# A change to a kernel

A Trainium2 kernel in raw Bass. Each change is traced through the code before it is run; then its result is given, and at the end why.

## The inputs

The reference program's inputs, by name, type and shape:

~~~text
L0_attn_x: float32 [8, 256, 128]
L0_attn_W_w: float32 [3072, 128]
L0_attn_W_b: float32 [3072]
L0_attn_out_w: float32 [128, 1024]
L0_attn_out_b: float32 [128]
L0_ffn_weight: float32 [128, 128]
L1_attn_in_proj_w: float32 [4, 512, 128]
L1_attn_conv_w: float32 [4, 256, 1, 4]
L1_attn_conv_b: float32 [4, 256]
L1_attn_x_proj_w: float32 [4, 40, 256]
L1_attn_dt_proj_w: float32 [4, 256, 8]
L1_attn_dt_proj_b: float32 [4, 256]
L1_attn_A_log: float32 [4, 256, 16]
L1_attn_D_skip: float32 [4, 256]
L1_attn_out_proj_w: float32 [4, 128, 256]
L1_attn_ln_w: float32 [4, 128]
L1_attn_ln_b: float32 [4, 128]
L1_attn_fnorm_w: float32 [128]
L1_attn_fnorm_b: float32 [128]
L1_ffn_router_w: float32 [16, 128]
L1_ffn_router_bias: float32 [16]
L1_ffn_up_proj: float32 [16, 128, 64]
L1_ffn_gate_proj: float32 [16, 128, 64]
L1_ffn_down_proj: float32 [16, 64, 128]
L1_ffn_sh_gate: float32 [128, 128]
L1_ffn_sh_up: float32 [128, 128]
L1_ffn_sh_down: float32 [128, 128]
L2_attn_wq_lin: float32 [128, 128]
L2_attn_bq_lin: float32 [128]
L2_attn_wk_lin: float32 [128, 128]
L2_attn_bk_lin: float32 [128]
L2_attn_wv_lin: float32 [128, 128]
L2_attn_bv_lin: float32 [128]
L2_attn_wq_loc: float32 [128, 128]
L2_attn_bq_loc: float32 [128]
L2_attn_wk_loc: float32 [128, 128]
L2_attn_bk_loc: float32 [128]
L2_attn_wv_loc: float32 [128, 128]
L2_attn_bv_loc: float32 [128]
L2_attn_wo: float32 [128, 128]
L2_attn_bo: float32 [128]
L2_attn_wg1: float32 [384, 128]
L2_attn_bg1: float32 [128]
L2_attn_wg2: float32 [128, 128]
L2_attn_bg2: float32 [128]
L2_attn_rel_bias: float32 [129, 16]
L2_attn_ln_g: float32 [128]
L2_attn_ln_b: float32 [128]
L2_ffn_router_w: float32 [128, 16]
L2_ffn_router_b: float32 [16]
L2_ffn_w1: float32 [16, 128, 256]
L2_ffn_b1: float32 [16, 256]
L2_ffn_w2: float32 [16, 256, 128]
L2_ffn_b2: float32 [16, 128]
L3_attn_Wqg: float32 [128, 1280]
L3_attn_Wkv: float32 [128, 1280]
L3_attn_Wout: float32 [1024, 128]
L3_ffn_qweights: int32 [6, 128, 128]
L3_ffn_scales: float32 [6, 128, 8]
L3_ffn_biases: float32 [6, 128]
L3_ffn_lora_a: float32 [6, 32, 128]
L3_ffn_lora_b: float32 [6, 128, 32]
L3_ffn_ln_gamma: float32 [3, 128]
L3_ffn_ln_beta: float32 [3, 128]
~~~

## The kernel

This version passes the check below. Parts that the changes do not touch are left out, as marked.

~~~python
from contextlib import ExitStack
import numpy as np
import concourse.bass as bass
from concourse import mybir
F32 = mybir.dt.float32
BF16 = mybir.dt.bfloat16
I32 = mybir.dt.int32
U32 = mybir.dt.uint32
ALU = mybir.AluOpType
ACT = mybir.ActivationFunctionType
AX_X = mybir.AxisListType.X
P = 128
B, S = 8, 256
TS = S // P
W = TS * P
# ... lines 16 to 20 left out
        taps=1024, inx=256, inz=256, cb=2, xp=208, dtw=256, dtb=2, alog=32, dsk=2,
        outw=256, lnw=1, lnb=1).items()},
# ... lines 23 to 40 left out
def make_sems(K, stage, names):
    sems = [K.sem_scope.enter_context(K.nc.semaphore(f"{stage}_{n}")) for n in names.split()]
    K.live_sems += sems
    return sems
def clear_sems(K):
    with K.nc.Block() as block:
        @block.sync
        def _(sp):
            for sem in K.live_sems:
                sp.sem_clear(sem)
    K.live_sems = []
    K.sem_scope.close()
def field(K, pack, name):
    at, n = pack_offset(pack, name)
    return K.pack[pack][:, at:at + n]
def chain(eng, sem):
    count = [0]
    eng.sem_clear(sem)
    def link(ins):
        count[0] += 1
        ins.then_inc(sem, 1)
        eng.wait_ge(sem, count[0])
    return link
class Norm:
    def __init__(self, K, stage):
        self.stats, self.rstd, self.xn, self.xt, self.pool = make_sems(
            K, stage, "ln_stats ln_rstd ln_xn ln_transposed ln_pool_chain")
        sb = K.sb
        self.bn = sb(f"{stage}_ln_bn", [P, TS, 6])
        self.mv = sb(f"{stage}_ln_mv", [P, TS, 2])
        self.rs = sb(f"{stage}_ln_rs", [P, TS])
        self.out = sb(f"{stage}_ln_xn", [P, W])
def norm_vector(K, N, dve, link, src, n, before=None):
    for j in range(TS):
        i = dve.bn_stats(N.bn[:, j, :], src(j))
    link(i)
    for j in range(TS):
        i = dve.bn_aggr(N.mv[:, j, :], N.bn[:, j, :])
    i.then_inc(N.stats, 1)
    dve.wait_ge(N.rstd, n + 1)
    for j in range(TS):
        i = dve.tensor_scalar(N.out[:, j * P:(j + 1) * P], src(j), N.mv[:, j, 0:1], N.rs[:, j:j + 1],
                              ALU.subtract, ALU.mult)
    i.then_inc(N.xn, 1)
def norm_pool(K, N, pool, n):
    pool.wait_ge(N.stats, n + 1)
    pool.sem_inc(N.pool, 1)
    pool.tensor_scalar(N.rs[:, :], N.mv[:, :, 1], EPS, None, ALU.add).then_inc(N.pool, 1)
    pool.wait_ge(N.pool, 2 * (n + 1))
    pool.tensor_tensor(N.rs[:, :], N.rs[:, :], K.neg_half[:, 0:TS], ALU.pow).then_inc(N.rstd, 1)
def norm_tensor(K, N, pe, n, dst):
    pe.wait_ge(N.xn, n + 1)
    for j in range(TS):
        i = pe.transpose(dst[:, j * P:(j + 1) * P], N.out[:, j * P:(j + 1) * P], K.ident[:, :])
    i.then_inc(N.xt, 1)
def stage_signed_ffn(K, tag):
    nc = K.nc
    with ExitStack() as scope:
        K.scope = scope
        N = Norm(K, tag)
# ... lines 101 to 103 left out
        link_s, xnt_ready, prod, done = make_sems(K, tag, "dve_chain xnt_ready product_ready seq_done")
# ... lines 105 to 137 left out
def stage_softmax_attention(K, tag):
# ... lines 139 to 141 left out
    with ExitStack() as scope:
        K.scope = scope
        sb = K.sb
        N = Norm(K, tag)
# ... lines 146 to 307 left out
        sb = K.sb
# ... lines 309 to 323 left out
        self.rest = sb(f"{stage}_comb_rest", [E, W])
        self.mid = sb(f"{stage}_comb_mid", [E, W], BF16)
        self.part = sb(f"{stage}_comb_parts", [PARTS, W], BF16)
# ... lines 327 to 373 left out
def stage_gated_experts(K, tag):
    nc = K.nc
    G = E // 2
    with ExitStack() as scope:
        K.scope = scope
        sb = K.sb
        N = Norm(K, tag)
        R = Router(K, tag, 2)
# ... lines 382 to 385 left out
        (link_s, xnt_ready, gu_ps, silu_ready, c_ps, gated_ready, hid_ready, y_ps, done, down_done, zeroed) = make_sems(
            K, tag, "dve_chain xnt_ready gate_up_product silu_ready comb_product gated_ready hidden_ready "
                    "y_product seq_done down_issued parts_zeroed")
# ... lines 389 to 394 left out
        with nc.Block() as block:
# ... lines 396 to 445 left out
            def _(pe):
                pe.wait_ge(K.consts_ready, K.N_CONST)
                pe.wait_ge(K.loaded["m1"], 16)
                with pe.Fori(0, B) as s:
# ... lines 450 to 459 left out
                    def spread(n):
                        g = ORDER[n]
                        if n >= 3:
                            pe.wait_ge(hid_ready, s * NG + n - 1)
                        pe.matmul(K.ps[4 + n % 2][:, 0:W], K.sel64[:, 2 * g * 64:(2 * g + 2) * 64],
                                  R.part[:, :], start=True, stop=True).then_inc(c_ps, 1)
# ... lines 466 to 469 left out
                    for n in range(NG):
# ... lines 471 to 479 left out
                        if n == NG - 1:
                            pe.wait_ge(down_done, s * NG + NG)
                            pe.sem_inc(y_ps, 1)
def stage_gelu_experts(K, tag):
    nc = K.nc
    with ExitStack() as scope:
        K.scope = scope
        sb = K.sb
        N = Norm(K, tag)
        R = Router(K, tag, 4)
# ... lines 490 to 492 left out
        (link_s, xnt_ready, h_ps, gelu_ready, c_ps, hid_ready, y_ps, done, down_done) = make_sems(
# ... lines 494 to 497 left out
        with nc.Block() as block:
            K.start_loads(block, tag)
            @block.vector
            def _(dve):
                dve.sem_inc(done, 1)
# ... lines 503 to 506 left out
                with dve.Fori(0, B) as s:
                    link = chain(dve, link_s)
                    norm_vector(K, N, dve, link, lambda j: K.x[:, bass.ds(s * W + j * P, P)], s)
                    dve.wait_ge(N.xt, s + 1)
# ... lines 511 to 513 left out
                    for e in range(E):
                        dve.wait_ge(gelu_ready, s * E + e + 1)
                        dve.wait_ge(c_ps, s * E + e + 1)
# ... lines 517 to 526 left out
                    i.then_inc(done, 1)
# ... lines 528 to 532 left out
            def _(act):
                act.wait_ge(K.loaded["m2"], 16)
                with act.Fori(0, B) as s:
                    route_scalar(K, R, act, s)
                    for e in range(E):
# ... lines 538 to 540 left out
                        for c in range(2):
                            i = act.activation(gelu[:, e % 2, c, :], K.ps[2 + e % 2][:, c * W:(c + 1) * W], ACT.Gelu,
                                               bias=b1[:, 2 * e + c:2 * e + c + 1])
                        i.then_inc(gelu_ready, 1)
            @block.tensor
            def _(pe):
                pe.wait_ge(K.consts_ready, K.N_CONST)
                pe.wait_ge(K.loaded["m2"], 16)
                with pe.Fori(0, B) as s:
                    norm_tensor(K, N, pe, s, K.ps[0])
                    pe.wait_ge(xnt_ready, s + 1)
                    pe.wait_ge(done, s + 1)
# ... lines 553 to 561 left out
                    def spread(e):
                        if e >= 2:
                            pe.wait_ge(hid_ready, s * E + e - 1)
                        pe.matmul(K.ps[4 + e % 2][:, 0:W], K.sel[0:PARTS, e * P:(e + 1) * P], R.part[:, :],
                                  start=True, stop=True).then_inc(c_ps, 1)
# ... lines 567 to 573 left out
                    spread(0)
                    spread(1)
                    for e in range(E):
                        pe.wait_ge(hid_ready, s * E + e + 1)
                        if e + 2 < E:
                            hidden(e + 2)
                            spread(e + 2)
                        for c in range(2):
                            for j in range(TS):
                                i = pe.matmul(K.ps[6 + j][:, 0:P], hid[:, e % 3, c, j * P:(j + 1) * P],
                                              w2[:, (2 * e + c) * P:(2 * e + c + 1) * P],
                                              start=False, stop=(e == E - 1 and c == 1))
                        i.then_inc(down_done, 1)
                    pe.wait_ge(down_done, s * E + E)
                    pe.sem_inc(y_ps, 1)
def stage_state_space(K, tag):
# ... lines 590 to 595 stand in the diff
        xm = sb(f"{tag}_xm", [P, B * W])
        aneg = sb(f"{tag}_a_neg", [P, L, C * NS])
        xpad = sb(f"{tag}_xn_padded", [P, KC - 1 + S])
        xc = sb(f"{tag}_conv", [P, 2, C, S])
        zs = sb(f"{tag}_gate", [P, 2, C, S])
        dt = sb(f"{tag}_dt", [P, 2, C, S])
        du = sb(f"{tag}_dt_u", [P, 2, C, S])
        part = sb(f"{tag}_bc_parts", [96, 2, S], BF16)
# ... lines 604 to 619 stand in the diff
        dve_s, exp_s, fold_s = make_sems(K, f"{tag}_in", "dve_chain a_exp folded")
        with nc.Block() as block:
            K.start_loads(block, tag)
            @block.vector
# ... lines 624 to 629 stand in the diff
                        i = dve.bn_stats(N0.bn[:, j, :], K.x[:, bass.ds(s * W + j * P, P)])
                    link(i)
                    for j in range(TS):
                        i = dve.bn_aggr(N0.mv[:, j, :], N0.bn[:, j, :])
                    i.then_inc(N0.stats, 1)
                    dve.wait_ge(N0.rstd, s + 1)
                    for j in range(TS):
                        dve.tensor_scalar(xm[:, bass.ds(s * W + j * P, P)], K.x[:, bass.ds(s * W + j * P, P)],
                                          N0.mv[:, j, 0:1], N0.rs[:, j:j + 1], ALU.subtract, ALU.mult)
                dve.wait_ge(exp_s, L)
                dve.tensor_scalar(aneg[:, :, :], aneg[:, :, :], -1.0, None, ALU.mult)
            @block.gpsimd
            def _(pool):
                with pool.Fori(0, B) as s:
                    norm_pool(K, N0, pool, s)
                pool.wait_ge(K.loaded["mb"], 16)
                for l in range(L):
                    taps, inx = field(K, "mb", f"taps{l}"), field(K, "mb", f"inx{l}")
                    for k in range(KC):
                        t = taps[:, k * 256:(k + 1) * 256]
                        pool.tensor_tensor(t, t, inx, ALU.mult).then_inc(fold_s, 1)
            @block.scalar
            def _(act):
                act.wait_ge(K.loaded["mb"], 16)
# ... lines 654 to 895 stand in the diff
    G, KW = 4, 160
    KEY0 = (0, S - KW)
    BAND0 = (HALF, 0)
    BW = P + 2 * HALF
    SCALE = float(np.float32(1.0 / np.sqrt(DH)))
    with ExitStack() as scope:
        K.scope = scope
        sb = K.sb
        N = Norm(K, f"{tag}_a")
        M = Norm(K, f"{tag}_b")
        ht = sb(f"{tag}_ht", [P, W])
        band = field(K, "a2", "band").rearrange("p (h j) -> p h j", h=H)
# ... lines 908 to 920 left out
        vw = sb(f"{tag}_v_window", [P, TS, P])
# ... lines 922 to 936 left out
        (dve_s, masked, ht_ready, ql_ps, qmin_ready, qexp_ready, kv_ps, kmin_ready, kexp_ready, kl_ready, kvs_ps,
         kvs_ready, lin_ps, lin_ready, qk_ps, qk_ready, v_ps, v_ready, sc_ps, max_ready, exp_ready, pt_ps, pt_ready,
         o_ps, win_ready, wint_ps, wint_ready, g1_ps, g1_ready, g2_ps, gate_ready, ot_ready, y_ps, done,
         hold) = make_sems(
            K, tag, "dve_chain band_masked ht_ready ql_product qmin_ready qexp_ready kv_product kmin_ready "
# ... lines 942 to 951 left out
        with nc.Block() as block:
            K.start_loads(block, tag)
            @block.vector
            def _(dve):
                dve.sem_inc(done, 1)
# ... lines 957 to 960 left out
                with dve.Fori(0, B) as s:
                    link = chain(dve, dve_s)
                    norm_vector(K, N, dve, link, lambda j: K.x[:, bass.ds(s * W + j * P, P)], s)
                    dve.wait_ge(N.xn, s + 1)
# ... lines 965 to 987 left out
                    dve.tensor_tensor(vtail[:, :], K.ps[7][0:HALF, 2 * P:3 * P], f("bvc")[0:HALF, :],
                                      ALU.add).then_inc(v_ready, 1)
                    for i in range(STEPS):
                        if i < H:
# ... lines 992 to 994 left out
                            dve.sem_inc(hold, 1)
# ... lines 996 to 1000 left out
                            dve.tensor_scalar(nmx[:, i, :], mx[:, i, :], -1.0, None, ALU.mult).then_inc(max_ready, 1)
# ... lines 1002 to 1004 left out
                        if i == 8:
# ... lines 1006 to 1008 left out
                            dve.tensor_tensor(lint[:, :], K.ps[0][:, 0:S], dinv[:, :], ALU.mult).then_inc(lin_ready, 1)
# ... lines 1010 to 1021 left out
                    dve.wait_ge(gate_ready, s + 1)
                    link(dve.tensor_tensor(gd[:, :], gate[:, :], diff[:, :], ALU.mult))
                    dve.tensor_tensor(ot[:, :], gd[:, :], wint[:, :], ALU.add).then_inc(ot_ready, 1)
                    xs = K.x[:, bass.ds(s * W, W)]
# ... lines 1026 to 1031 left out
                    dve.tensor_tensor(xs, K.ps[0][:, 0:W], xs, ALU.add).then_inc(done, 1)
# ... lines 1033 to 1044 left out
            def _(act):
                act.wait_ge(K.loaded["a2"], 16)
                with act.Fori(0, B) as s:
# ... lines 1048 to 1053 left out
                    for i in range(STEPS):
                        if i < H:
# ... lines 1056 to 1058 left out
                            for t in range(TS):
                                k = act.activation(pr[:, i % 3, t, :], sc[:, i % 2, t, :], ACT.Exp,
                                                   bias=nmx[:, i, t:t + 1], accum_out=rsum[:, t, i:i + 1])
# ... lines 1062 to 1155 left out
def stage_quantised_ffn(K, tag):
    nc = K.nc
    NB, U = 3, 4
    with ExitStack() as scope:
        K.scope = scope
        sb = K.sb
        w = sb(f"{tag}_w", [P, 6 * P])
        bn = sb(f"{tag}_bn", [P, U, TS, 6])
        mv = sb(f"{tag}_mv", [P, U, TS, 2])
        rs = sb(f"{tag}_rs", [P, U, TS])
# ... lines 1166 to 1176 left out
        bias = f("bias")
        NL = (NB + 1) * U
        with nc.Block() as block:
            K.start_loads(block, tag)
            @block.vector
            def _(dve):
# ... lines 1183 to 1186 left out
                link(dve.tensor_tensor(w[:, :], w[:, :], f("scale"), ALU.mult))
# ... lines 1188 to 1190 left out
                with dve.Fori(0, B // U) as s:
# ... lines 1192 to 1204 left out
                    xt = lambda u: lambda j: K.x[:, bass.ds((s * U + u) * W + j * P, P)]
# ... lines 1206 to 1229 left out
                    for u in range(U):
                        dve.wait_ge(h_ready, s * NL + NB * U + u + 1)
                        xs = K.x[:, bass.ds((s * U + u) * W, W)]
# ... lines 1233 to 1258 left out
            def _(act):
                act.wait_ge(K.loaded["f3"], 16)
                with act.Fori(0, B // U) as s:
                    for b in range(NB):
# ... lines 1263 to 1266 left out
                        for u in range(U):
                            act.wait_ge(ynt_ps, e + u + 1)
                            act.activation(gt[:, u, :], K.ps[4 + u % 2][:, 0:W], ACT.Gelu, bias=f("bet")[:, b:b + 1],
                                           scale=f("gam")[:, b:b + 1]).then_inc(gt_ready, 1)
# ... lines 1271 to 1314 left out
def stage_squared_relu_attention(K, tag):
# ... lines 1316 to 1319 left out
    with ExitStack() as scope:
        K.scope = scope
        sb = K.sb
        N = Norm(K, tag)
# ... lines 1324 to 1548 left out
    K = Core()
    K.nc = nc
# ... lines 1551 to 1554 left out
        K.sem_scope = ctx.enter_context(ExitStack())
        K.live_sems = []
        K.scope = ctx
        K.sb = lambda name, shape, dt=F32: K.scope.enter_context(nc.sbuf_tensor(name, shape, dt))
        K.ps = [ctx.enter_context(nc.psum_tensor(f"bank{i}", [P, 512], F32)) for i in range(8)]
        K.x = K.sb("x", [P, B * W])
        K.ident = K.sb("identity", [P, P])
        K.neg_half = K.sb("neg_half", [P, 8])
        K.neg_one = K.sb("neg_one", [P, 1])
        K.ones = K.sb("ones", [P, P])
        K.quad = K.sb("quadrant_ones", [P, 4])
        K.iota16 = K.sb("iota16", [P, E])
        K.sel64 = K.sb("select_64", [PARTS, E * 64], BF16)
        K.sel = K.sb("select", [96, 32 * P], BF16)
        K.qw = K.sb("qweights", [P, 6 * P], I32)
# ... lines 1570 to 1574 left out
        K.pack = {p: region[REGION[p]] for p in used}
        K.loaded = {p: ctx.enter_context(nc.semaphore(f"loaded_{p}")) for p in used}
        K.loaded_x, K.loaded_q, K.consts_ready, K.const_chain, K.stored = (
            ctx.enter_context(nc.semaphore(n)) for n in
            ("loaded_x", "loaded_q", "consts_ready", "const_chain", "stored"))
        K.N_CONST = 1
# ... lines 1581 to 1587 left out
        K.start_loads = start_loads
# ... lines 1589 to 1600 left out
                def link(ins):
                    nonlocal n
                    n += 1
                    ins.then_inc(K.const_chain, 1)
                    pool.wait_ge(K.const_chain, n)
# ... lines 1606 to 1656 left out
    mb = {}
# ... lines 1658 to 1660 left out
        xp = np.concatenate([bc, bc, bc, a["x_proj_w"][:8].T], axis=1)
        dtw = np.zeros((P, 256), np.float32)
# ... lines 1663 to 1708 left out
~~~

## The check

Each version is built for the chip and then run in the instruction-level simulator with its race detector on. The run must end, and the outputs must be finite and agree with the reference within bounds. A version can fail by a data race, a semaphore race, a deadlock, NaN or inf, wrong values, a read of memory that it has not written, or a refusal by the build. The simulator fills memory that was never written with NaN and refuses most reads of bytes that still belong to an earlier tile. The race detector takes semaphore waits and drains, with what follows from them, as order. Queue order serves between TensorE's matmuls and transposes, except in the row-tile case below; on another engine it does not order a compute instruction's write after an earlier compute instruction's read, whatever the distance. It also counts as data races, when nothing orders them, two engines on one PSUM bank and 32-partition quadrant, reads included; two matmuls from different row tiles of one tiling mode into one bank and quadrant; and two Pool instructions in which different Q7 cores both read or both write the same 16 partitions, the cores being counted from each operand's start partition. A wait on an engine's compute instruction covers its earlier compute instructions. Most reads of SBUF or PSUM bytes last written under another tensor's name are refused, padding included.

## Change 1, to the kernel above

~~~diff
--- before.py
+++ after.py
@@ -590,6 +590,7 @@
     nc = K.nc
     L, NS, KC = 4, 16, 4
     C = 2
+    R = 4
     with ExitStack() as scope:
         K.scope = scope
         sb = K.sb
@@ -604,16 +605,17 @@
         rest = sb(f"{tag}_bc_rest", [96, S])
         mid = sb(f"{tag}_bc_mid", [96, S], BF16)
         dtr = sb(f"{tag}_dt_rank", [P, S])
-        v = sb(f"{tag}_dt_raw", [P, C, S])
+        v = sb(f"{tag}_dt_positive", [P, C, S])
         va = sb(f"{tag}_dt_abs", [P, C, S])
         ve = sb(f"{tag}_dt_exp", [P, C, S])
         vl = sb(f"{tag}_dt_ln", [P, C, S])
         vu = sb(f"{tag}_dt_one_plus", [P, C, S])
-        da = sb(f"{tag}_decay", [P, 3, C, S])
-        csb = sb(f"{tag}_c_spread", [P, 3, S])
-        dbu = sb(f"{tag}_dbu", [P, 2, C, S])
-        h = sb(f"{tag}_state", [P, 3, C, S])
-        hc = sb(f"{tag}_state_c", [P, 3, C, S])
+        vw = sb(f"{tag}_dt_correction", [P, C, S])
+        da = sb(f"{tag}_decay", [P, R, C, S])
+        csb = sb(f"{tag}_c_spread", [P, R, S])
+        dbu = sb(f"{tag}_dbu", [P, R, C, S])
+        h = sb(f"{tag}_state", [P, R, C, S])
+        hc = sb(f"{tag}_state_c", [P, R, C, S])
         yf = sb(f"{tag}_y", [P, C, S])
         yg = sb(f"{tag}_y_gated", [P, C, S])
         N0 = Norm(K, f"{tag}_in")
@@ -624,6 +626,7 @@
             def _(dve):
                 link = chain(dve, dve_s)
                 link(dve.memset(xpad[:, :], 0.0))
+                link(dve.memset(da[:, :, 1, 0:1], 0.0))
                 with dve.Fori(0, B) as s:
                     link = chain(dve, dve_s)
                     for j in range(TS):
@@ -654,242 +657,286 @@
                 for l in range(L):
                     act.activation(aneg[:, l, :], field(K, "mb", f"alog{l}"), ACT.Exp).then_inc(exp_s, 1)
         clear_sems(K)
-        for l in range(L):
-            state_space_layer(K, f"{tag}{l}", l, dict(locals()))
-            clear_sems(K)
+        state_space_layers(K, tag, dict(locals()))
+        clear_sems(K)
         add_s, = make_sems(K, tag, "added")
         with nc.Block() as block:
             @block.vector
             def _(dve):
                 dve.tensor_tensor(K.x[:, :], K.x[:, :], xm[:, :], ALU.add).then_inc(add_s, 1)
                 dve.wait_ge(add_s, 1)
-def state_space_layer(K, tag, l, m):
+AT = dict(dve_stats=0, dve_norm=1, pool_rstd=0, pe_in=0, act_in=1, pe_conv0=1, pe_conv1=2, pe_gate=3, act_conv=5,
+          act_gate=6, pe_bc=4, act_bc=7, dve_bc=7, pe_dt=6, act_exp=9, act_ln=10, dve_ln=10, pool_dt=11,
+          dve_y=2, pe_out=1, dve_add=5)
+def state_space_layers(K, tag, m):
     nc = K.nc
-    NS, KC, C = m["NS"], m["KC"], m["C"]
-    (xm, aneg, xpad, xc, zs, dt, du, part, rest, mid, dtr, v, va, ve, vl, vu, da, csb, dbu, h, hc, yf, yg) = (
-        m[n] for n in "xm aneg xpad xc zs dt du part rest mid dtr v va ve vl vu da csb dbu h hc yf yg".split())
-    f = lambda n: field(K, "mb", f"{n}{l}")
+    L, NS, KC, C, R = m["L"], m["NS"], m["KC"], m["C"], m["R"]
+    (xm, aneg, xpad, xc, zs, dt, du, part, rest, mid, dtr, v, va, ve, vl, vu, vw, da, csb, dbu, h, hc, yf, yg) = (
+        m[n] for n in "xm aneg xpad xc zs dt du part rest mid dtr v va ve vl vu vw da csb dbu h hc yf yg".split())
+    flat = lambda a: a.rearrange("p c t -> p (c t)")
+    halves = lambda a: a.unsqueeze(1).broadcast_to([P, C, S])
     with ExitStack() as scope:
         K.scope = scope
         N = Norm(K, tag)
-        (dve_s, act_s, pool_s, xn_ready, xin_ps, z_ps, xc_ready, z_ready, bc_ps, part_ready, dtr_ready, dt_ps,
-         v_ready, ln_ready, dt_ready, du_ready, b_ps, c_ps, c_ready, da_ready, h_ready, hc_ready, sum_done,
-         yg_ready, out_ps, done, b_used, pool_hold, states_done) = make_sems(
-            K, tag, "dve_chain act_chain pool_chain xn_ready conv_product gate_product conv_ready gate_ready "
-                    "bc_product parts_ready dt_rank_ready dt_product dt_raw_ready ln_ready dt_ready dtu_ready "
-                    "b_spread c_spread c_ready decay_ready state_ready state_c_ready sum_issued y_gated_ready "
-                    "out_product seq_done b_used pool_hold states_done")
-        AT_NORM, AT_IN, AT_SILU, AT_BC, AT_DT, AT_LN, AT_DU = 0, 2, 4, 6, 8, 9, 11
-        def over_sequences(eng, prepare, main):
-            prepare(0, 0, range(NS))
-            with eng.Fori(0, B - 2, 2) as s:
-                for q in range(2):
-                    main(s + q, q, True)
-            main(B - 2, 0, True)
-            main(B - 1, 1, False)
+        (dve_s, act_s, xn_ready, xin_ps, z_ps, xc_ready, z_ready, bc_ps, part_ready, dtr_ready, dt_ps,
+         vu_ready, ln_ready, vw_ready, dt_ready, du_ready, b_ps, c_ps, c_ready, da_ready, h_ready, hc_ready, sum_done,
+         yg_ready, out_ps, done, b_used) = make_sems(
+            K, tag, "dve_chain act_chain xn_ready conv_product gate_product conv_ready gate_ready "
+                    "bc_product parts_ready dt_rank_ready dt_product one_plus_ready ln_ready correction_ready dt_ready "
+                    "dtu_ready b_spread c_spread c_ready decay_ready state_ready state_c_ready sum_issued "
+                    "y_gated_ready out_product unit_done b_used")
+        f = lambda l, n: field(K, "mb", f"{n}{l}")
+        def over_units(eng, main):
+            for l in range(L):
+                main(l, 0, 0, (l - 1, B - 1) if l > 0 else None, (l, 1))
+                with eng.Fori(0, (B - 2) // 2) as pair:
+                    for d in (1, 2):
+                        main(l, pair * 2 + d, d % 2, (l, pair * 2 + (d - 1)), (l, pair * 2 + (d + 1)))
+                main(l, B - 1, 1, (l, B - 2), (l + 1, 0) if l + 1 < L else None)
         with nc.Block() as block:
             @block.vector
             def _(dve):
-                dve.sem_inc(done, 1)
-                def prepare(s, q, places):
-                    for n in places:
-                        if n == AT_NORM:
-                            link = chain(dve, dve_s)
-                            norm_vector(K, N, dve, link, lambda j: xm[:, bass.ds(s * W + j * P, P)], s)
-                        if n == AT_BC:
-                            link = chain(dve, dve_s)
-                            dve.wait_ge(bc_ps, s + 1)
-                            link(dve.tensor_copy(part[:, q, :], K.ps[0][0:96, 0:S]))
-                            link(dve.tensor_tensor(rest[:, :], K.ps[0][0:96, 0:S], part[:, q, :], ALU.subtract))
-                            link(dve.tensor_copy(mid[:, :], rest[:, :]))
-                            dve.tensor_copy(part[32:64, q, :], mid[32:64, :]).then_inc(part_ready, 1)
-                            dve.tensor_tensor(part[64:96, q, :], rest[64:96, :], mid[64:96, :],
-                                              ALU.subtract).then_inc(part_ready, 1)
-                def main(s, q, nxt):
-                    dve.wait_ge(du_ready, s + 1)
+                dve.sem_inc(b_used, 2)
+                dve.sem_inc(h_ready, R)
+                dve.sem_inc(done, 2)
+                def prepare(l, s, q, n):
+                    u = s + l * B
+                    xs = lambda j: xm[:, bass.ds(s * W + j * P, P)]
+                    if n == AT["dve_stats"]:
+                        link = chain(dve, dve_s)
+                        if l > 0:
+                            dve.wait_ge(done, u - B + 3)
+                        for j in range(TS):
+                            i = dve.bn_stats(N.bn[:, j, :], xs(j))
+                        link(i)
+                        for j in range(TS):
+                            i = dve.bn_aggr(N.mv[:, j, :], N.bn[:, j, :])
+                        i.then_inc(N.stats, 1)
+                    if n == AT["dve_norm"]:
+                        dve.wait_ge(N.rstd, u + 1)
+                        for j in range(TS):
+                            i = dve.tensor_scalar(N.out[:, j * P:(j + 1) * P], xs(j), N.mv[:, j, 0:1],
+                                                  N.rs[:, j:j + 1], ALU.subtract, ALU.mult)
+                        i.then_inc(N.xn, 1)
+                    if n == AT["dve_bc"]:
+                        link = chain(dve, dve_s)
+                        dve.wait_ge(bc_ps, u + 1)
+                        link(dve.tensor_copy(part[:, q, :], K.ps[0][0:96, 0:S]))
+                        link(dve.tensor_tensor(rest[:, :], K.ps[0][0:96, 0:S], part[:, q, :], ALU.subtract))
+                        link(dve.tensor_copy(mid[:, :], rest[:, :]))
+                        dve.tensor_copy(part[32:64, q, :], mid[32:64, :]).then_inc(part_ready, 1)
+                        dve.tensor_tensor(part[64:96, q, :], rest[64:96, :], mid[64:96, :],
+                                          ALU.subtract).then_inc(part_ready, 1)
+                    if n == AT["dve_ln"]:
+                        link = chain(dve, dve_s)
+                        dve.wait_ge(vu_ready, u + 1)
+                        link(dve.scalar_tensor_tensor(vw[:, :, :], vu[:, :, :], -1.0, ve[:, :, :], ALU.add,
+                                                      ALU.subtract))
+                        dve.tensor_tensor(vw[:, :, :], vw[:, :, :], v[:, :, :], ALU.subtract).then_inc(vw_ready, 1)
+                def end(l, s, q, n):
+                    u = s + l * B
+                    if n == AT["dve_y"]:
+                        link = chain(dve, dve_s)
+                        dve.wait_ge(sum_done, (u + 1) * NS + R)
+                        for c in range(C):
+                            i = dve.scalar_tensor_tensor(yf[:, c, :], xc[:, q, c, :], f(l, "dsk")[:, c:c + 1],
+                                                         K.ps[6 + q][:, c * S:(c + 1) * S], ALU.mult, ALU.add)
+                        link(i)
+                        dve.tensor_tensor(yg[:, :, :], yf[:, :, :], zs[:, q, :, :], ALU.mult).then_inc(yg_ready, 1)
+                    if n == AT["dve_add"]:
+                        dve.wait_ge(out_ps, u + 1)
+                        xs = xm[:, bass.ds(s * W, W)]
+                        dve.tensor_tensor(xs, K.ps[6 + q][:, 0:W], xs, ALU.add).then_inc(done, 1)
+                def input_term(g, q, n):
+                    dve.wait_ge(h_ready, g + 1)
+                    dve.wait_ge(b_ps, g + 1)
+                    dve.tensor_tensor(dbu[:, n % R, :, :], du[:, q, :, :], halves(K.ps[2 + n % 2][:, 0:S]),
+                                      ALU.mult).then_inc(b_used, 1)
+                def main(l, s, q, last, nxt):
+                    u = s + l * B
                     for n in range(NS):
-                        dve.wait_ge(b_ps, s * NS + n + 1)
-                        for c in range(C):
-                            i = dve.tensor_tensor(dbu[:, n % 2, c, :], du[:, q, c, :], K.ps[2 + n % 2][:, 0:S],
-                                                  ALU.mult)
-                        i.then_inc(b_used, 1)
-                        for c in range(C):
-                            dve.wait_ge(da_ready, (s * NS + n) * C + c + 1)
-                            if c == 0:
-                                dve.wait_ge(b_used, s * NS + n + 1)
-                                if n == 0:
-                                    dve.wait_ge(states_done, s + 1)
-                                if n >= 3:
-                                    dve.wait_ge(hc_ready, (s * NS + n - 2) * C)
-                            dve.tensor_tensor_scan(h[:, n % 3, c, :], da[:, n % 3, c, :], dbu[:, n % 2, c, :],
-                                                   0.0, ALU.mult, ALU.add).then_inc(h_ready, 1)
+                        g = u * NS + n
+                        if n + 1 < NS:
+                            input_term(g + 1, q, n + 1)
+                        elif nxt:
+                            dve.wait_ge(du_ready, u + 2)
+                            input_term(g + 1, 1 - q, 0)
+                        dve.wait_ge(b_used, g + 3)
+                        dve.wait_ge(hc_ready, g + 1)
+                        dve.wait_ge(da_ready, g + 1)
+                        dve.tensor_tensor_scan(flat(h[:, n % R, :, :]), flat(da[:, n % R, :, :]),
+                                               flat(dbu[:, n % R, :, :]), 0.0, ALU.mult,
+                                               ALU.add).then_inc(h_ready, 1)
+                        if last:
+                            end(*last, 1 - q, n)
                         if nxt:
-                            prepare(s + 1, 1 - q, [n])
-                    link = chain(dve, dve_s)
-                    dve.wait_ge(sum_done, (s + 1) * NS)
-                    for c in range(C):
-                        i = dve.scalar_tensor_tensor(yf[:, c, :], xc[:, q, c, :], f("dsk")[:, c:c + 1],
-                                                     K.ps[6 + c][:, 0:S], ALU.mult, ALU.add)
-                    link(i)
-                    dve.tensor_tensor(yg[:, :, :], yf[:, :, :], zs[:, q, :, :], ALU.mult).then_inc(yg_ready, 1)
-                    dve.wait_ge(out_ps, s + 1)
-                    xs = xm[:, bass.ds(s * W, W)]
-                    dve.tensor_tensor(xs, K.ps[0][:, 0:W], xs, ALU.add).then_inc(done, 1)
-                dve.sem_inc(states_done, 1)
-                over_sequences(dve, prepare, main)
+                            prepare(*nxt, 1 - q, n)
+                for n in range(NS):
+                    prepare(0, 0, 0, n)
+                dve.wait_ge(du_ready, 1)
+                input_term(0, 0, 0)
+                over_units(dve, main)
+                for n in range(NS):
+                    end(L - 1, B - 1, 1, n)
             @block.gpsimd
             def _(pool):
-                def prepare(s, q, places):
-                    for n in places:
-                        if n == AT_NORM:
-                            norm_pool(K, N, pool, s)
-                        if n == AT_DU:
-                            pool.wait_ge(ln_ready, s + 1)
-                            pool.sem_inc(pool_hold, 1)
-                            pool.sem_clear(pool_s)
-                            pool.tensor_tensor(vu[:, :, :], va[:, :, :], ve[:, :, :], ALU.subtract).then_inc(pool_s, 1)
-                            pool.wait_ge(pool_s, 1)
-                            pool.tensor_tensor(vl[:, :, :], vl[:, :, :], vu[:, :, :], ALU.subtract).then_inc(pool_s, 1)
-                            pool.wait_ge(pool_s, 2)
-                            pool.tensor_tensor(dt[:, q, :, :], v[:, :, :], vl[:, :, :], ALU.add).then_inc(dt_ready, 1)
-                            pool.wait_ge(dt_ready, s + 1)
-                            pool.tensor_tensor(du[:, q, :, :], dt[:, q, :, :], xc[:, q, :, :], ALU.mult).then_inc(du_ready, 1)
-                def main(s, q, nxt):
+                pool.sem_inc(hc_ready, R)
+                def prepare(l, s, q, n):
+                    u = s + l * B
+                    if n == AT["pool_rstd"]:
+                        norm_pool(K, N, pool, u)
+                    if n == AT["pool_dt"]:
+                        pool.wait_ge(ln_ready, u + 1)
+                        pool.wait_ge(vw_ready, u + 1)
+                        pool.tensor_tensor(dt[:, q, :, :], vl[:, :, :], vw[:, :, :],
+                                           ALU.subtract).then_inc(dt_ready, 1)
+                        pool.wait_ge(dt_ready, u + 1)
+                        pool.tensor_tensor(du[:, q, :, :], dt[:, q, :, :], xc[:, q, :, :], ALU.mult).then_inc(du_ready, 1)
+                def main(l, s, q, last, nxt):
                     for n in range(NS):
-                        pool.wait_ge(c_ready, s * NS + n + 1)
-                        if n == 0:
-                            pool.wait_ge(states_done, s + 1)
-                        if n >= 3:
-                            pool.wait_ge(sum_done, s * NS + n - 2)
-                        for c in range(C):
-                            pool.wait_ge(h_ready, (s * NS + n) * C + c + 1)
-                            pool.tensor_tensor(hc[:, n % 3, c, :], h[:, n % 3, c, :], csb[:, n % 3, :],
-                                               ALU.mult).then_inc(hc_ready, 1)
+                        g = (s + l * B) * NS + n
+                        pool.wait_ge(c_ready, g + 3)
+                        pool.wait_ge(sum_done, g + 1)
+                        pool.wait_ge(h_ready, g + 1 + R)
+                        pool.tensor_tensor(hc[:, n % R, :, :], h[:, n % R, :, :], halves(csb[:, n % R, :]),
+                                           ALU.mult).then_inc(hc_ready, 1)
                         if nxt:
-                            prepare(s + 1, 1 - q, [n])
-                over_sequences(pool, prepare, main)
+                            prepare(*nxt, 1 - q, n)
+                for n in range(NS):
+                    prepare(0, 0, 0, n)
+                over_units(pool, main)
             @block.scalar
             def _(act):
-                def prepare(s, q, places):
-                    for n in places:
-                        if n == AT_IN:
-                            act.wait_ge(N.xt, s + 1)
-                            act.activation(xpad[:, KC - 1:KC - 1 + S], K.ps[0][:, 0:S], ACT.Identity,
-                                           bias=f("lnb"), scale=f("lnw")).then_inc(xn_ready, 1)
-                        if n == AT_SILU:
-                            act.wait_ge(xin_ps, s + 1)
-                            for c in range(C):
-                                i = act.activation(xc[:, q, c, :], K.ps[0][:, c * S:(c + 1) * S], ACT.Silu,
-                                                   bias=f("cb")[:, c:c + 1])
-                            i.then_inc(xc_ready, 1)
-                            act.wait_ge(z_ps, s + 1)
-                            act.activation(zs[:, q, :, :].rearrange("p c t -> p (c t)"), K.ps[1][:, :],
-                                           ACT.Silu).then_inc(z_ready, 1)
-                        if n == AT_BC:
-                            act.wait_ge(bc_ps, s + 1)
-                            act.activation(dtr[96:104, :], K.ps[0][96:104, 0:S], ACT.Copy).then_inc(dtr_ready, 1)
-                        if n == AT_LN:
-                            act.sem_clear(act_s)
-                            act.wait_ge(dt_ps, s + 1)
-                            for c in range(C):
-                                i = act.activation(v[:, c, :], K.ps[1][:, c * S:(c + 1) * S], ACT.Identity,
-                                                   bias=f("dtb")[:, c:c + 1])
-                            i.then_inc(v_ready, 1)
-                            act.wait_ge(v_ready, s + 1)
-                            act.activation(va[:, :, :], v[:, :, :], ACT.Abs).then_inc(act_s, 1)
-                            act.wait_ge(act_s, 1)
-                            act.activation(ve[:, :, :], va[:, :, :], ACT.Exp, scale=-1.0).then_inc(act_s, 1)
-                            act.wait_ge(act_s, 2)
-                            act.activation(vu[:, :, :], ve[:, :, :], ACT.Identity, bias=K.ones[:, 0:1]).then_inc(act_s, 1)
-                            act.activation(v[:, :, :], v[:, :, :], ACT.Relu)
-                            act.wait_ge(act_s, 3)
-                            act.activation(vl[:, :, :], vu[:, :, :], ACT.Ln)
-                            act.activation(va[:, :, :], vu[:, :, :], ACT.Identity,
-                                           bias=K.neg_one[:, 0:1]).then_inc(ln_ready, 1)
-                def main(s, q, nxt):
-                    act.wait_ge(du_ready, s + 1)
+                act.sem_inc(c_ready, 2)
+                def prepare(l, s, q, n):
+                    u = s + l * B
+                    if n == AT["act_in"]:
+                        act.wait_ge(N.xt, u + 1)
+                        act.activation(xpad[:, KC - 1:KC - 1 + S], K.ps[0][:, 0:S], ACT.Identity,
+                                       bias=f(l, "lnb"), scale=f(l, "lnw")).then_inc(xn_ready, 1)
+                    if n == AT["act_conv"]:
+                        act.wait_ge(xin_ps, u + 1)
+                        for c in range(C):
+                            i = act.activation(xc[:, q, c, :], K.ps[0][:, c * S:(c + 1) * S], ACT.Silu,
+                                               bias=f(l, "cb")[:, c:c + 1])
+                        i.then_inc(xc_ready, 1)
+                        act.wait_ge(z_ps, u + 1)
+                        act.activation(flat(zs[:, q, :, :]), K.ps[1][:, :], ACT.Silu).then_inc(z_ready, 1)
+                    if n == AT["act_bc"]:
+                        act.wait_ge(bc_ps, u + 1)
+                        act.activation(dtr[96:104, :], K.ps[0][96:104, 0:S], ACT.Copy).then_inc(dtr_ready, 1)
+                    if n == AT["act_exp"]:
+                        act.sem_clear(act_s)
+                        act.wait_ge(dt_ps, u + 1)
+                        for c in range(C):
+                            i = act.activation(va[:, c, :], K.ps[1][:, c * S:(c + 1) * S], ACT.Abs,
+                                               bias=f(l, "dtb")[:, c:c + 1])
+                        i.then_inc(act_s, 1)
+                        for c in range(C):
+                            act.activation(v[:, c, :], K.ps[1][:, c * S:(c + 1) * S], ACT.Relu,
+                                           bias=f(l, "dtb")[:, c:c + 1])
+                        act.wait_ge(act_s, 1)
+                        act.activation(ve[:, :, :], va[:, :, :], ACT.Exp, scale=-1.0).then_inc(act_s, 1)
+                    if n == AT["act_ln"]:
+                        act.wait_ge(act_s, 2)
+                        act.activation(vu[:, :, :], ve[:, :, :], ACT.Identity, bias=K.ones[:, 0:1]).then_inc(vu_ready, 1)
+                        act.wait_ge(vu_ready, u + 1)
+                        act.activation(vl[:, :, :], vu[:, :, :], ACT.Ln).then_inc(ln_ready, 1)
+                def main(l, s, q, last, nxt):
+                    u = s + l * B
+                    act.wait_ge(du_ready, u + 1)
                     for n in range(NS):
-                        if n == 0:
-                            act.wait_ge(states_done, s + 1)
-                        if n >= 3:
-                            act.wait_ge(h_ready, (s * NS + n - 2) * C)
+                        g = u * NS + n
+                        act.wait_ge(h_ready, g + 1)
                         for c in range(C):
-                            act.activation(da[:, n % 3, c, :], dt[:, q, c, :], ACT.Exp,
-                                           scale=aneg[:, l, c * NS + n:c * NS + n + 1]).then_inc(da_ready, 1)
-                        act.wait_ge(c_ps, s * NS + n + 1)
-                        if n >= 3:
-                            act.wait_ge(hc_ready, (s * NS + n - 2) * C)
-                        act.activation(csb[:, n % 3, :], K.ps[4 + n % 2][:, 0:S], ACT.Copy).then_inc(c_ready, 1)
+                            i = act.activation(da[:, n % R, c, c:S], dt[:, q, c, c:S], ACT.Exp,
+                                               scale=aneg[:, l, c * NS + n:c * NS + n + 1])
+                        i.then_inc(da_ready, 1)
+                        act.wait_ge(c_ps, g + 1)
+                        act.wait_ge(hc_ready, g + 1)
+                        act.activation(csb[:, n % R, :], K.ps[4 + n % 2][:, 0:S], ACT.Copy).then_inc(c_ready, 1)
                         if nxt:
-                            prepare(s + 1, 1 - q, [n])
-                over_sequences(act, prepare, main)
+                            prepare(*nxt, 1 - q, n)
+                for n in range(NS):
+                    prepare(0, 0, 0, n)
+                over_units(act, main)
             @block.tensor
             def _(pe):
-                def prepare(s, q, places):
-                    for n in places:
-                        if n == AT_IN:
-                            norm_tensor(K, N, pe, s, K.ps[0])
-                            pe.wait_ge(xn_ready, s + 1)
-                            for c in range(C):
-                                for k in range(KC):
-                                    i = pe.matmul(K.ps[0][:, c * S:(c + 1) * S],
-                                                  f("taps")[:, k * 256 + c * P:k * 256 + (c + 1) * P],
-                                                  xpad[:, k:k + S], start=(k == 0), stop=(k == KC - 1))
-                            i.then_inc(xin_ps, 1)
-                            for c in range(C):
-                                i = pe.matmul(K.ps[1][:, c * S:(c + 1) * S], f("inz")[:, c * P:(c + 1) * P],
-                                              xpad[:, KC - 1:KC - 1 + S], start=True, stop=True)
-                            i.then_inc(z_ps, 1)
-                        if n == AT_BC:
-                            pe.wait_ge(xc_ready, s + 1)
-                            for c in range(C):
-                                i = pe.matmul(K.ps[0][0:104, 0:S], f("xp")[:, c * 104:(c + 1) * 104],
-                                              xc[:, q, c, :], start=(c == 0), stop=(c == C - 1))
-                            i.then_inc(bc_ps, 1)
-                        if n == AT_DT:
-                            pe.wait_ge(dtr_ready, s + 1)
-                            pe.wait_ge(z_ready, s + 1)
-                            for c in range(C):
-                                i = pe.matmul(K.ps[1][:, c * S:(c + 1) * S], f("dtw")[96:104, c * P:(c + 1) * P],
-                                              dtr[96:104, :], start=True, stop=True)
-                            i.then_inc(dt_ps, 1)
-                def main(s, q, nxt):
-                    pe.wait_ge(part_ready, 2 * (s + 1))
-                    def spread(n):
-                        if n >= 2:
-                            pe.wait_ge(b_used, s * NS + n - 1)
-                        pe.matmul(K.ps[2 + n % 2][:, 0:S], K.sel[:, n * P:(n + 1) * P], part[:, q, :],
-                                  start=True, stop=True).then_inc(b_ps, 1)
-                        if n >= 2:
-                            pe.wait_ge(c_ready, s * NS + n - 1)
-                        pe.matmul(K.ps[4 + n % 2][:, 0:S], K.sel[:, (NS + n) * P:(NS + n + 1) * P], part[:, q, :],
-                                  start=True, stop=True).then_inc(c_ps, 1)
-                    spread(0)
-                    spread(1)
+                pe.sem_inc(sum_done, R)
+                def convolve(l, c):
+                    for k in range(KC):
+                        i = pe.matmul(K.ps[0][:, c * S:(c + 1) * S],
+                                      f(l, "taps")[:, k * 256 + c * P:k * 256 + (c + 1) * P],
+                                      xpad[:, k:k + S], start=(k == 0), stop=(k == KC - 1))
+                    return i
+                def prepare(l, s, q, n):
+                    u = s + l * B
+                    if n == AT["pe_in"]:
+                        norm_tensor(K, N, pe, u, K.ps[0])
+                    if n == AT["pe_conv0"]:
+                        pe.wait_ge(xn_ready, u + 1)
+                        convolve(l, 0)
+                    if n == AT["pe_conv1"]:
+                        convolve(l, 1).then_inc(xin_ps, 1)
+                    if n == AT["pe_gate"]:
+                        for c in range(C):
+                            i = pe.matmul(K.ps[1][:, c * S:(c + 1) * S], f(l, "inz")[:, c * P:(c + 1) * P],
+                                          xpad[:, KC - 1:KC - 1 + S], start=True, stop=True)
+                        i.then_inc(z_ps, 1)
+                    if n == AT["pe_bc"]:
+                        pe.wait_ge(xc_ready, u + 1)
+                        for c in range(C):
+                            i = pe.matmul(K.ps[0][0:104, 0:S], f(l, "xp")[:, c * 104:(c + 1) * 104],
+                                          xc[:, q, c, :], start=(c == 0), stop=(c == C - 1))
+                        i.then_inc(bc_ps, 1)
+                    if n == AT["pe_dt"]:
+                        pe.wait_ge(dtr_ready, u + 1)
+                        pe.wait_ge(z_ready, u + 1)
+                        for c in range(C):
+                            i = pe.matmul(K.ps[1][:, c * S:(c + 1) * S], f(l, "dtw")[96:104, c * P:(c + 1) * P],
+                                          dtr[96:104, :], start=True, stop=True)
+                        i.then_inc(dt_ps, 1)
+                def spread(g, q, n):
+                    pe.wait_ge(b_used, g + 1)
+                    pe.matmul(K.ps[2 + n % 2][:, 0:S], K.sel[:, n * P:(n + 1) * P], part[:, q, :],
+                              start=True, stop=True).then_inc(b_ps, 1)
+                    pe.wait_ge(c_ready, g + 1)
+                    pe.matmul(K.ps[4 + n % 2][:, 0:S], K.sel[:, (NS + n) * P:(NS + n + 1) * P], part[:, q, :],
+                              start=True, stop=True).then_inc(c_ps, 1)
+                def out_product(l, s, q):
+                    pe.wait_ge(yg_ready, s + l * B + 1)
+                    for j in range(TS):
+                        for c in range(C):
+                            i = pe.matmul(K.ps[6 + q][:, j * P:(j + 1) * P], yg[:, c, j * P:(j + 1) * P],
+                                          f(l, "outw")[:, c * P:(c + 1) * P], start=(c == 0), stop=(c == C - 1))
+                    i.then_inc(out_ps, 1)
+                AHEAD = 3
+                def main(l, s, q, last, nxt):
+                    u = s + l * B
                     for n in range(NS):
+                        g = u * NS + n
+                        if n + AHEAD < NS:
+                            spread(g + AHEAD, q, n + AHEAD)
+                        elif nxt:
+                            if n + AHEAD == NS:
+                                pe.wait_ge(part_ready, 2 * (u + 2))
+                            spread(g + AHEAD, 1 - q, n + AHEAD - NS)
                         if n == 0:
-                            pe.wait_ge(done, s + 1)
+                            pe.wait_ge(done, u + 1)
+                        pe.wait_ge(hc_ready, g + 1 + R)
+                        pe.matmul(K.ps[6 + q][:, :], K.ident[:, :], flat(hc[:, n % R, :, :]),
+                                  start=(n == 0), stop=(n == NS - 1)).then_inc(sum_done, 1)
+                        if last and n == AT["pe_out"]:
+                            out_product(*last, 1 - q)
                         if nxt:
-                            prepare(s + 1, 1 - q, [n])
-                        for c in range(C):
-                            pe.wait_ge(hc_ready, (s * NS + n) * C + c + 1)
-                            i = pe.matmul(K.ps[6 + c][:, 0:S], K.ident[:, :], hc[:, n % 3, c, :],
-                                          start=(n == 0), stop=(n == NS - 1))
-                        i.then_inc(sum_done, 1)
-                        if n + 2 < NS:
-                            spread(n + 2)
-                    pe.wait_ge(sum_done, (s + 1) * NS)
-                    pe.sem_inc(states_done, 1)
-                    pe.wait_ge(yg_ready, s + 1)
-                    if nxt:
-                        pe.wait_ge(part_ready, 2 * (s + 2))
-                        pe.wait_ge(dtr_ready, s + 2)
-                    for j in range(TS):
-                        for c in range(C):
-                            i = pe.matmul(K.ps[0][:, j * P:(j + 1) * P], yg[:, c, j * P:(j + 1) * P],
-                                          f("outw")[:, c * P:(c + 1) * P], start=(c == 0), stop=(c == C - 1))
-                    i.then_inc(out_ps, 1)
-                over_sequences(pe, prepare, main)
+                            prepare(*nxt, 1 - q, n)
+                for n in range(NS):
+                    prepare(0, 0, 0, n)
+                pe.wait_ge(part_ready, 2)
+                for n in range(AHEAD):
+                    spread(n, 0, n)
+                over_units(pe, main)
+                out_product(L - 1, B - 1, 1)
 def stage_window_linear_attention(K, tag):
     nc = K.nc
     H, DH, HALF = 16, 8, 32
~~~

### Trace

1. The diff in order.
   - `R = 4` is added.
   - `v` is renamed and `vw` is new. `da, csb, h, hc` go from 3 to 4 slots, `dbu` from 2 to 4.
   - A memset of `da[:, :, 1, 0:1]` joins the first Block.
   - One call, `state_space_layers`, replaces four, with table `AT` and a single Block over units u = l*8+s.
   - `over_units` replaces `over_sequences`. `states_done`, `v_ready`, `pool_s` and `pool_hold` go; `vu_ready` and `vw_ready` come.
   - DVE: biased semaphores, `input_term` one ahead, one flattened scan per n, and the previous unit's tail at places 2 and 5.
   - Pool: `hc` in one instruction, shorter `dt`. ACT: Abs and Relu straight from PSUM.
   - PE: spreads 3 ahead, state sum in bank 6+q, output product at place 1.

2. Units. Layer l runs s=0 with q=0, then pairs 0..2 giving s=1,2 | 3,4 | 5,6 with q=1,0, then s=7 with q=1. `last` and `nxt` have parity 1-q every time, including (l,7) to (l+1,0). Since NS=16, n%R equals g%4 and n%2 equals g%2 across units, and spreading n+3-16 at n=13 hits bank 2, slot 0 as g=16 should.

3. Biases. `b_used` starts at 2, so `wait_ge(b_used, g + 3)` means input g is done, and PE's `b_used, g+1` means input g-2 is done: the last reader of the same b bank. `c_ready` starts at 2 with the same reading for copies; Pool's `g + 3` means copy g. `h_ready`, `hc_ready` and `sum_done` start at 4: `g + 1` means item g-4, `g + 1 + R` means item g. `da_ready` starts at 0 and rises once per n. `done` starts at 2: PE's `done, u + 1` means the add of unit u-2, the last reader of bank 6+q. Each initial increment precedes the same engine's later ones, so no wait has two orders of meeting it.

4. Ring slots. ACT writes `da` slot g%4 after scan g-4. `dbu` is written after `h_ready, g+1`, so after the scan that read it. The scan writes `h` after hc g-4 has read it. Pool writes `hc` after sum g-4. ACT writes `csb` after hc g-4. All five close, DVE's own write after read included, since the wait is explicit.

5. Does the flattened scan carry channel half 0 into half 1? ACT writes `da[:, n % R, c, c:S]`: all 256 columns for c=0, columns 1..255 for c=1. Element (1,0) keeps the linked memset's 0 in all four slots, so the state there is 0*h + dbu. Half 0 starts from 0.0. The bytes are written under the same tensor name, so no NaN enters.

6. Deadlock, prologue. DVE place 0 gives stats, Pool rstd, DVE place 1 xn, PE the transpose, ACT xpad, and so on to `du_ready`=1. PE `spread(0)` and `spread(1)` pass on the bias of 2; `spread(2)` needs b_used 3 (input 0, needing only b_ps 1) and c_ready 3 (ACT copy 0, needing c_ps 1). Closed.

7. Deadlock, a middle unit. PE place 0 waits for DVE place 1, which needs input 2 (spread earlier), da 1, and Pool place 0; ACT reaches da 1 before its own place 1. PE place 1 waits for `yg_ready` from DVE place 2: that needs input 3, spread at PE n=0, and da 2, where ACT place 1 waits only for PE place 0. PE 4 waits for ACT 5: c_ps of 5 came at PE n=2, and `xin_ps`, `z_ps` at places 2 and 3. PE 6 waits for ACT 7: c_ps of 7 came at PE n=4. DVE 7 needs input 8, spread at PE n=5, before PE 6. ACT 9 needs PE 6, and its c_ps of 9 came at PE n=6's spread. DVE 10 needs ACT 10; Pool 11 needs both.

8. Deadlock, unit boundary. At PE n=15 the spread for next n=2 needs input next-0 and copy next-0. DVE issues that input at n=15 before scan 15, after `du_ready, u+2` from Pool place 11. ACT enters the next unit on the same semaphore, needs scan 12 and hc 12, and c_ps next-0 from PE n=13. None needs PE's sum 15. The last unit has `nxt` None and spreads nothing more; DVE's final `end` loop waits sum_done 516, then out_ps 32, which PE's trailing `out_product` supplies.

9. Can ACT overwrite `xc` and `zs` of parity 1-q at place 5 while DVE's place 2 still reads them for the previous unit? `h_ready` at n=5 proves only scan 1, which is too early. ACT also waits `xin_ps`; PE issues conv1 at place 2, after `out_product` waited `yg_ready`. That multiply follows the xc reads and reads zs itself. It closes.

10. Tail buffers. `yf` is read by the multiply; DVE waits `out_ps` before the next unit's rewrite, and the same wait covers `yg`'s PE readers. `out_product` overwrites bank 6+(1-q) only after `yg_ready`, so DVE's reads there are over. PE meanwhile sums in the other bank. The add at place 5 reads the old bank; PE returns to it only after `done`.

11. Banks 0 and 1. Transposes overwrite bank 0 after `N.xn` (later than DVE's bc reads) and PE's earlier `dtr_ready` wait. Conv0 follows `xn_ready`. Conv1's start clears bits of the completed conv0 half, not data, as the Trainium skill's PSUM page says, and nothing adds to that half again. At place 7 DVE reads partitions 0..95 and ACT 96..103, different quadrants. Bank 1: dt products follow `z_ready`; the next gate product follows a later ACT `xn_ready`, covering Abs and Relu reads. That also orders the row-tile change from partitions 96..103.

12. dt arithmetic. `vw` = (vu-1)-ve, then minus v after a link; dt = vl-vw = ln(1+e)-((1+e)-1-e)+relu, the old value. DVE waits `vu_ready`, which follows ve and Relu on ACT. Pool waits `ln_ready` and `vw_ready`. Rewrites of v, va, ve, vu, vl follow ACT's `du_ready` wait; DVE's rewrite of `vw` follows its own. `act_s` reaches 2, is waited, then cleared. dt and du slots are rewritten after ln_ready and vw_ready, later than the previous unit's readers.

13. Norm buffers and xm. bn is rewritten after DVE waited rstd; mv, rs, N.out after the chain ending in du_ready. Stats in layer l>0 wait `done, u - B + 3`, i.e. the add of unit u-8: for (1,7) that is unit 7, added in unit 8 at n=5, long before. part slots are rewritten after bc_ps, beyond the last spread of that parity; rest and mid after b_ps, which followed part_ready.

14. Legality. The sum matmul has 512 fp32 columns, exactly one bank. `input_term` and the yf op have one PSUM input each. Pool touches no PSUM. Broadcast operands step 0 on reads only. Whether `unsqueeze` builds cannot be seen in use, but the form is ordinary. Semaphore values reach 516, against 256 before; the Trainium skill does not give a ceiling.

15. Space. Growth is vw 2, da 2, csb 1, dbu 4, h 2, hc 2 = 13 KiB per partition. Region sizes (lines 1570 to 1574) are left out, so no total can be formed.

16. Weighing. No slot, bank or count fails. The riskiest access is ACT's rewrite of `xc` at place 5, closed by `pe.wait_ge(yg_ready, s + l * B + 1)` ahead of `xin_ps`. Residual risk is the unseen space total and builder details. Forecast: passes.

Verdict before the run: it passes the check (chance of passing: 82 in 100).

### Result

The version passed the check.

## Why change 1 passed

A near version failed with a data race:

~~~text
RaceCondition: Single-core race (core 0)
WRITE(mam_dbu) without proper synchronization with prior op READ(mam_dbu) which is DVE instruction #1158, but this WRITE is only synchronized with DVE instructions through #1156.
Prior Instruction I-1823 : DVE TensorScalarPtr wait:S[mam_decay_ready]>=2 out=[dt.float32@mam_state_set+512:[[2048, 128], [1, 512]]] in=[dt.float32@mam_decay_set+512:[[2048, 128], [1, 512]], 0, dt.float32@mam_dbu_set+512:[[1024, 128], [1, 512]]] op0=AluOpType.mult reverse0=False op1=AluOpType.add reverse1=False apply_transpose=False is_tensor_scalar_addr=False is_scalar_tensor_tensor=True is_tensor_tensor_scan=True negate_second_output=False  update:S[mam_state_ready]++1
[cut]
~~~

From that version to this one:

~~~diff
--- before.py
+++ after.py
@@ -614,5 +614,5 @@
         da = sb(f"{tag}_decay", [P, R, C, S])
         csb = sb(f"{tag}_c_spread", [P, R, S])
-        dbu = sb(f"{tag}_dbu", [P, 2, C, S])
+        dbu = sb(f"{tag}_dbu", [P, R, C, S])
         h = sb(f"{tag}_state", [P, R, C, S])
         hc = sb(f"{tag}_state_c", [P, R, C, S])
@@ -666,7 +666,7 @@
                 dve.tensor_tensor(K.x[:, :], K.x[:, :], xm[:, :], ALU.add).then_inc(add_s, 1)
                 dve.wait_ge(add_s, 1)
-AT = dict(dve_stats=0, dve_norm=1, pool_rstd=0, pe_in=0, act_in=1, pe_conv0=2, pe_conv1=3, pe_gate=4, act_conv=4,
-          act_gate=6, pe_bc=6, act_bc=7, dve_bc=8, pe_dt=7, act_exp=8, act_ln=10, dve_ln=11, pool_dt=12,
-          dve_y=2, pe_out=3, dve_add=5)
+AT = dict(dve_stats=0, dve_norm=1, pool_rstd=0, pe_in=0, act_in=1, pe_conv0=1, pe_conv1=2, pe_gate=3, act_conv=5,
+          act_gate=6, pe_bc=4, act_bc=7, dve_bc=7, pe_dt=6, act_exp=9, act_ln=10, dve_ln=10, pool_dt=11,
+          dve_y=2, pe_out=1, dve_add=5)
 def state_space_layers(K, tag, m):
     nc = K.nc
@@ -749,6 +749,7 @@
                         dve.tensor_tensor(xs, K.ps[6 + q][:, 0:W], xs, ALU.add).then_inc(done, 1)
                 def input_term(g, q, n):
+                    dve.wait_ge(h_ready, g + 1)
                     dve.wait_ge(b_ps, g + 1)
-                    dve.tensor_tensor(dbu[:, n % 2, :, :], du[:, q, :, :], halves(K.ps[2 + n % 2][:, 0:S]),
+                    dve.tensor_tensor(dbu[:, n % R, :, :], du[:, q, :, :], halves(K.ps[2 + n % 2][:, 0:S]),
                                       ALU.mult).then_inc(b_used, 1)
                 def main(l, s, q, last, nxt):
@@ -765,5 +766,5 @@
                         dve.wait_ge(da_ready, g + 1)
                         dve.tensor_tensor_scan(flat(h[:, n % R, :, :]), flat(da[:, n % R, :, :]),
-                                               flat(dbu[:, n % 2, :, :]), 0.0, ALU.mult,
+                                               flat(dbu[:, n % R, :, :]), 0.0, ALU.mult,
                                                ALU.add).then_inc(h_ready, 1)
                         if last:
~~~

The riskiest place is `dbu`. DVE writes it one state ahead of the scan, and DVE's own earlier scan is the last reader of the slot. The check states that queue order on DVE does not order a write after an earlier read.

In this version `dve.wait_ge(h_ready, g + 1)` stands before the write. With `dve.sem_inc(h_ready, R)`, the value g + 1 means that scan g-4 has finished. That scan is the last reader of slot `n % R`, so four slots and the wait match exactly.

The near version had two slots and only `dve.wait_ge(b_ps, g + 1)`. Its message names scan 1 as the reader: `mam_decay_ready` >= 2, with `dbu` read at offset 512, which is slot 1. The unsynchronised write is likely input term 3, issued at n=2 into that slot before scan 2. The `b_ps` increment that it waited for proved nothing about scan 1. DVE was synchronised only through #1156, and the read was #1158.

With two slots, the wait `g + 1` would still have been too weak, since it proves only scan g-4 while the reader is scan g-2. The four slots are what decides. In the passing version PE issues the spread for input g after it has waited for hc g-4, so `b_ps` g+1 already implies scan g-4, and the added wait states that order directly. The changed `AT` places do not touch this pair.

The trace in hindsight. The forecast was right. Step 4 decided it: "`dbu` is written after `h_ready, g+1`, so after the scan that read it", recounted as 4 + (g-4+1) = g+1. Step 3's biases support it.

The counts 516, 32 and 13 KiB recount correctly. Step 16 ranked the `xc` rewrite as riskiest; that place closes too, but the near fault lay at `dbu`.

Steps 14 and 15 left doubts open. The result settles that the `unsqueeze` broadcast builds, that the 13 KiB fits, and that values up to 516 are accepted by the build and simulator; their behaviour on a chip was not run. The space total rested on left-out lines.

To carry over. When a change makes a DVE instruction write a ring slot ahead of the DVE instruction that consumes it, find the slot's last reader and check that a wait before the write, with its semaphore bias counted, proves that reader finished for the actual number of slots.
